# A change to a kernel

A Trainium2 kernel in Tile. Each change is traced through the code before it is run; then its result is given, and at the end why.

## The inputs

The reference program's inputs, by name, type and shape:

~~~text
x: float32 [4, 1024, 1024]
fside_BxSxS_0: float32 [4, 1024, 1024]
cond_512: float32 [4, 256]
L0_cond_w: float32 [1024]
L0_cond_u: float32 [1024]
L0_ffn_workspace: float32 [16, 1024]
L0_ffn_compete_w: float32 [16, 1024]
L0_ffn_compete_b: float32 [16]
L0_ffn_write_w: float32 [1024, 1024]
L0_ffn_write_b: float32 [1024]
L0_ffn_in_proj_w: float32 [3072, 1024]
L0_ffn_in_proj_b: float32 [3072]
L0_ffn_out_proj_w: float32 [1024, 1024]
L0_ffn_out_proj_b: float32 [1024]
L0_ffn_ig_w: float32 [1, 1024]
L0_ffn_ig_b: float32 [1]
L0_ffn_norm_pre_w: float32 [1024]
L0_ffn_norm_post_w: float32 [1024]
~~~

## The kernel

This version passes the check below. Parts that the changes do not touch are left out, as marked.

~~~python
import math
from contextlib import ExitStack
import concourse.bass as bass
import concourse.tile as tile
from concourse import mybir
from concourse.bass import ts
from concourse.masks import make_identity
from concourse._compat import with_exitstack
F32 = mybir.dt.float32
U32 = mybir.dt.uint32
AF = mybir.ActivationFunctionType
ALU = mybir.AluOpType
AX = mybir.AxisListType
PSUM = bass.MemoryType.PSUM
DRAM = bass.MemoryType.DRAM
P = 128
B, L, D = 4, 1024, 1024
S, K, NB = 16, 4, 2
H = 16
HD = D // H
NK = D // P
NT = L // P
NJ = H // 2
R = B * S
C = H * S
EPS = 1e-6
EXP_CLAMP = math.exp(30.0)
DEN_MIN = 1e-8
DEN_MAX = 3e38
GAP_MIN = 1e-9
EXP_LN_SET = 6
SCALE = 1.0 / math.sqrt(HD)
@with_exitstack
def kernel_body(
    ctx: ExitStack,
    tc: tile.TileContext,
    x: bass.AP,
    xt: bass.AP,
    ft: bass.AP,
    cond: bass.AP,
# ... lines 41 to 57 left out
    out: bass.AP,
):
    nc = tc.nc
    TD = cond.shape[1]
    dram = ctx.enter_context(tc.tile_pool(name="dram", bufs=1, space=DRAM))
    const = ctx.enter_context(tc.tile_pool(name="const", bufs=1))
    small = ctx.enter_context(tc.tile_pool(name="small", bufs=4))
    rows = [dram.tile([B * L, D], F32, name=f"rows{n}") for n in range(NB)]
    turned_rows = [dram.tile([NT, P, NK, P], F32, name=f"turned_rows{b}") for b in range(B)]
    pin = tc.keep_in_program_order
    def move(dst, src, engine=nc.sync):
        pin(engine.dma_start(dst, src))
    weights = ctx.enter_context(tc.tile_pool(name="weights", bufs=1))
    def wide(name):
        return weights.tile([P, 2, D], F32, tag="wide", bufs=9, name=name)
    def load_rows(w, n, name):
        wj = wide(name)
        move(wj, w[ts(n, 2 * P), :].rearrange("(j p) d -> p j d", p=P))
        return wj
    def load_kv(n, blk, engine=nc.sync):
        j2, w = n // 2, (wk, wv)[n % 2]
        wj = wide(f"wkv{blk}_{n}")
        move(wj, w[ts(j2, 2)].rearrange("j p k c -> p j (k c)"), engine)
        return wj.rearrange("p j (k c) -> p j k c", c=P)
    wo_next, ww_sb, wkv = [], [], []
    def load_ahead(blk, n):
        if n < 4:
            ww_sb.append(load_rows(ww, n, f"ww{blk}_{n}"))
        else:
            wkv.append(load_kv(n - 4, blk))
    def hold_clock(bank, n):
        for _ in range(n):
            pin(nc.tensor.matmul(bank, ident, npost_bc[:, :512], start=True, stop=True))
    rc_stack = ExitStack()
    rc = rc_stack.enter_context(tc.tile_pool(name="rec_const", bufs=1))
    rec_stack = ExitStack()
    rec = rec_stack.enter_context(tc.tile_pool(name="rec", bufs=1))
    rec_ps = rec_stack.enter_context(tc.tile_pool(name="rec_ps", bufs=1, space=PSUM))
    cond_sb = rec.tile([P, L], F32, tag="late_stage", bufs=1, name="cond_sb")
    cond_sb = cond_sb.rearrange("p (b n) -> p b n", n=TD)
    nc.sync.dma_start(cond_sb, cond.partition_broadcast(P))
    w_sb = rc.tile([P, NK], F32, name="w_sb")
    nc.sync.dma_start(w_sb, w_decay)
    def load(i):
        kf = rec.tile([P, L], F32, tag="kf", bufs=4, name=f"kf_{i}")
        move(kf, ft[i // NK, ts(i % NK, P), :])
        return kf
    kf = {0: load(0)}
    ident = const.tile([P, P], F32, name="ident")
    make_identity(nc, ident)
    stack = const.tile([P, S], F32, name="stack")
    nc.vector.tensor_reduce(
        stack, ident.rearrange("p (q e) -> p e q", q=4)[:, :S, :], AX.X, ALU.add
    )
    pick = const.tile([P, B, S], F32, name="pick")
    nc.vector.tensor_copy(pick, ident.rearrange("p (b c) -> p b c", b=B)[:, :, :S])
    pick = pick.rearrange("p b s -> p (b s)")
    both_halves = const.tile([P, R], F32, name="both_halves")
    nc.vector.tensor_tensor(both_halves, ident[:, :R], ident[:, R:], ALU.add)
    minus_half = const.tile([P, 1], F32, name="minus_half")
    nc.gpsimd.memset(minus_half, -0.5)
    logits = const.tile([P, L], F32, name="logits")
    nc.gpsimd.memset(logits, 0.0)
    first_row = const.tile([P, 1], F32, name="first_row")
    npost_bc = const.tile([P, D], F32, name="npost_bc")
    cb_col = const.tile([P, 1], F32, name="cb_col")
    nc.gpsimd.memset(cb_col, 0.0)
    for b in range(B):
        nc.vector.memset(first_row[32 * b : 32 * b + 32, :], float(b * L))
        nc.sync.dma_start(cb_col[32 * b : 32 * b + S, :], cb)
    npre_sb = rc.tile([P, NK], F32, name="npre_sb")
    nc.sync.dma_start(npre_sb, npre)
    cw_sb = rc.tile([P, NK, S], F32, name="cw_sb")
# ... lines 131 to 134 left out
    bq_sb = const.tile([P, NJ], F32, name="bq_sb")
    nc.sync.dma_start(bq_sb, bq)
    kv_bias = const.tile([P, NJ, 2], F32, name="kv_bias")
# ... lines 138 to 140 left out
    def load_exp_ln():
        return nc.scalar.add_instruction(
            mybir.InstLoadActFuncSet(
                name=nc.get_next_instruction_name(),
                engine=mybir.EngineType.Activation,
                act_func_set_id=EXP_LN_SET,
            )
        )
    load_exp_ln()
    def inv_rms(total, parts, n, name):
        mean = small.tile([P, n], F32, tag=f"mean{n}", name=f"mean_{name}")
        nc.vector.tensor_scalar(mean[:parts], total, 1.0 / D, EPS, ALU.mult, ALU.add)
        r = small.tile([P, n], F32, tag=f"inv{n}", name=f"inv_{name}")
        nc.gpsimd.tensor_tensor(
            r[:parts], mean[:parts], minus_half[:parts].to_broadcast([parts, n]), ALU.pow
        )
        return r
    lhs = rc.tile([P, NK + 1, 2, S], F32, name="lhs")
# ... lines 159 to 161 left out
    spread = rc.tile([P, B, 2, S], F32, name="spread")
# ... lines 163 to 167 left out
    npost_col = const.tile([P, NK], F32, name="npost_col")
    bo_col = const.tile([P, NK], F32, name="bo_col")
    cw_pad = const.tile([P, NK, 2 * S], F32, name="cw_pad")
    nc.gpsimd.memset(cw_pad, 0.0)
    cw_next = cw_pad[:, :, :S]
    wo_cw = const.tile([P, NJ, S], F32, name="wo_cw")
    u_sb = rc.tile([P, NK], F32, name="u_sb")
    nc.sync.dma_start(u_sb, u)
    decay = rc.tile([P, B, NK], F32, name="decay")
    log_gap = rc.tile([P, B, NK], F32, name="log_gap")
    clamp_gap = rc.tile([P, B, NK], F32, name="clamp_gap")
    turn = rc.tile([P, B, NK], F32, name="turn")
    gain = rc.tile([P, B], F32, name="gain")
    half_log_gain = rc.tile([P, B], F32, name="half_log_gain")
    twice_root = rc.tile([P, B], F32, name="twice_root")
    plus_half = rc.tile([P, 1], F32, name="plus_half")
    minus_ident = rc.tile([P, P], F32, name="minus_ident")
    nc.scalar.activation(w_sb, w_sb, AF.Exp)
    nc.scalar.activation(w_sb, w_sb, AF.Exp, scale=-1.0)
    tf = rc.tile([P, B], F32, name="tf")
# ... lines 188 to 191 left out
    half = rc.tile([P, B], F32, name="half")
# ... lines 193 to 203 left out
    gap = rc.tile([P, B * NK], F32, name="gap")
# ... lines 205 to 212 left out
    with rec_stack:
        columns = rec_ps.tile([P, 512], F32, tag="columns", bufs=1, name="columns")
        dec_ps = columns[:, : B * NK].rearrange("p (b k) -> p b k", k=NK)
        edges = rc.tile([P, 8, 2], F32, name="edges")
        nc.vector.tensor_copy(dec_ps, decay)
        raw = rec_ps.tile([P, L], F32, name="raw")
        HK = NK // 2
        gate = {}
        def load_gates(n):
            gate[n] = rec.tile([P, HK, L], F32, tag="gate", bufs=3, name=f"gate{n}")
            for k in range(HK):
                move(gate[n][:, k, :], xt[n // 2, ts(n % 2 * HK + k, P), :])
        def gates(n):
            pin(nc.scalar.activation(gate[n], gate[n], AF.Sigmoid))
            pin(load_exp_ln())
        def gate_of(i):
            return gate[i // HK][:, i % HK, :]
        every = slice(0, L)
        def terms_exp(i, kf, parts=(every,)):
            b, k = i // NK, i % NK
            ek = rec.tile([P, L], F32, tag="ek", bufs=2, name=f"ek_{i}")
            for part in parts:
                pin(
                    nc.scalar.activation(
                        ek[:, part], kf[:, part], AF.Exp, bias=log_gap[:, b, k : k + 1]
                    )
                )
            return ek
        def terms(i, kf, ek, parts=(every,)):
            b, k = i // NK, i % NK
            for part in parts:
                pin(
                    nc.gpsimd.tensor_scalar(
                        ek[:, part], ek[:, part], clamp_gap[:, b, k : k + 1], 0.0, ALU.min, ALU.max
                    )
                )
            ekv = rec.tile([P, L], F32, tag="ekv", bufs=2, name=f"ekv_{i}")
            for part in parts:
                pin(nc.gpsimd.tensor_tensor(ekv[:, part], ek[:, part], kf[:, part], ALU.mult))
            return ekv
        def own_exp(i, kf, own):
            pin(nc.scalar.activation(own, kf, AF.Exp, bias=u_sb[:, i % NK : i % NK + 1]))
        def scan(dst, src, i, start, back):
            dec = dec_ps[:, i // NK, i % NK : i % NK + 1].to_broadcast([P, dst.shape[1]])
            way = slice(None, None, -1) if back else slice(None)
            pin(
                nc.vector.tensor_tensor_scan(
                    dst[:, way], dec, src[:, way], start, ALU.mult, ALU.add
                )
            )
        def sums_a(i, ek, ekv, parts, own_exp, between):
            b, k = i // NK, i % NK
            both = rec.tile([P, 2, L], F32, tag="both", bufs=2, name=f"both_{i}")
            edge = edges[:, i % 8, :]
            def make_edge(n):
                pin(nc.scalar.mul(edge[:, n : n + 1], both[:, n, L - 1 : L], turn[:, b, k : k + 1]))
# ... lines 269 to 290 left out
        def den_sum(both, own):
            den = both[:, 0, :]
            pin(nc.vector.scalar_tensor_tensor(den, own, EXP_CLAMP, den, ALU.min, ALU.add))
        def own_value(i, kf, own):
            ov = rec.tile([P, L], F32, tag="ov", bufs=1, name=f"ov_{i}")
            pin(nc.vector.scalar_tensor_tensor(ov, own, EXP_CLAMP, kf, ALU.min, ALU.mult))
            return ov
        def add_negated(num_ps, src, first, halves=(0, 1)):
            for h in halves:
                pin(
                    nc.tensor.matmul(
                        num_ps[:, ts(h, 512)],
                        minus_ident,
                        src[:, ts(h, 512)],
                        start=first,
                        stop=not first,
                    )
                )
        def floor(both):
            den = both[:, 0, :]
            pin(nc.gpsimd.tensor_scalar(den, den, DEN_MAX, DEN_MIN, ALU.min, ALU.max))
        def numerator(i, both, edge):
            num = both[:, 1, :]
            scan(num, num, i, edge[:, 1:2], True)
        def numerator_half(i, both, edge, h):
            num = both[:, 1, ts(h, 512)]
            scan(num, num, i, edge[:, 1:2] if h else both[:, 1, 512:513], True)
        def guess(i, both, parts=(every,)):
            quo = rec.tile([P, L], F32, tag="quo", bufs=2, name=f"quo_{i}")
# ... lines 320 to 332 left out
        def gated(i, both, quo, part=every):
            xk = gate_of(i)[:, part]
            den = both[:, 0, part]
            pin(nc.gpsimd.tensor_tensor(den, den, quo[:, part], ALU.mult))
            pin(nc.gpsimd.tensor_tensor(xk, xk, quo[:, part], ALU.mult))
        def newton(i, both, quo, num_ps, part=every, out=None):
            b = i // NK
            pin(
                nc.vector.scalar_tensor_tensor(
                    both[:, 0, part] if out is None else out[:, part],
                    both[:, 0, part],
                    twice_root[:, b : b + 1],
                    num_ps[:, part],
                    ALU.subtract,
                    ALU.mult,
                )
            )
        def product(i, factor, engine, part=every):
            xk = gate_of(i)[:, part]
            pin(engine.tensor_tensor(xk, xk, factor[:, part], ALU.mult))
        def square(i, quo, part=every):
            pin(nc.scalar.activation(quo[:, part], gate_of(i)[:, part], AF.Square))
# ... lines 355 to 367 left out
        def turn_half(i, h):
            xk = gate_of(i)
            ptr = rec_ps.tile([P, 4, P], F32, tag="ptr", bufs=1, name=f"ptr_{i}_{h}")
            for q in range(4):
                pin(nc.tensor.transpose(ptr[:, q, :], xk[:, ts(4 * h + q, P)], ident))
            return lambda stage: pin(nc.scalar.copy(stage[:, 4 * h : 4 * h + 4, :], ptr))
        def staged(i):
            tag = "late_stage" if i % HK == 2 else "stage"
            return rec.tile([P, NT, P], F32, tag=tag, bufs=1, name=f"stage_{i}")
        def send(i, stage):
            b, k = i // NK, i % NK
            pin(
                nc.scalar.dma_start(
                    rows[0][ts(b, L), ts(k, P)].rearrange("(t p) c -> p t c", p=P), stage
                )
            )
        def store_turned(i):
            b, k = i // NK, i % NK
            move(
                turned_rows[b][:, :, k, :].rearrange("t p c -> p t c"),
                gate_of(i).rearrange("p (t c) -> p t c", c=P),
            )
        def weight_rows(j):
            return wo_next[j // 2][:, j % 2, :]
        def turn_weights(j, h):
            part = weight_rows(j)[:, ts(h, 512)]
            ptr = rec_ps.tile([P, 4, P], F32, tag="ptr", bufs=1, name=f"pwt_{j}_{h}")
            for q in range(4):
                pin(nc.tensor.transpose(ptr[:, q, :], part[:, ts(q, P)], ident))
            pin(nc.scalar.copy(part.rearrange("p (q c) -> p q c", c=P), ptr))
        def group_products(j2):
            acc = rec_ps.tile([P, 4, P], F32, tag="ptr", bufs=1, name=f"acc_{j2}")
            for n in range(2):
                for o in (0, 2, 4, 6, 1, 3, 5, 7):
                    pin(
                        nc.tensor.matmul(
                            acc[ts(o // 2, 2 * S), n, :],
                            cw_pad[:, o, :],
# ... lines 406 to 409 left out
                    )
            pin(nc.scalar.copy(wo_next[j2][:, :, :P], acc[:, :2, :]))
        def group_sums():
            pc = rec_ps.tile([P, 4, P], F32, tag="ptr", bufs=1, name="pc")[:, 0, :]
            for j in range(NJ):
                pin(
                    nc.tensor.matmul(
                        pc[:, ts(j, S)], weight_rows(j)[:, :P], stack, start=True, stop=True
                    )
                )
            pin(nc.scalar.copy(wo_cw.rearrange("p j s -> p (j s)"), pc))
        projection = []
        for j2 in range(NJ // 2):
            for n in range(4):
                projection.append(lambda j=2 * j2 + n // 2, h=n % 2: turn_weights(j, h))
            projection.append(lambda j2=j2: group_products(j2))
        projection.append(group_sums)
        N = B * NK
# ... lines 428 to 437 left out
        for i in range(N):
            past, older = i >= 1, i >= 2
            if i + 3 < N:
                kf[i + 3] = load(i + 3)
            own[i] = rec_ps.tile([P, L], F32, tag="own", bufs=1, name=f"own_{i}")
            both[i], edge[i] = sums_a(
                i,
                ek[i],
                ekv[i],
                [every] if past else halves,
                lambda: own_exp(i, kf[i], own[i]),
                lambda: gates(i // HK) if i % HK == 0 else late_copy() if late_copy else None,
            )
            late_copy = None
            if i == 0:
                move(npost_col, npost.rearrange("(k p) -> p k", p=P))
                move(bo_col, bo.rearrange("(k p) -> p k", p=P))
            if i == 3:
                move(npost_bc, npost.partition_broadcast(P))
            if i % HK == 3 and i // HK + 2 < N // HK:
                load_gates(i // HK + 2)
            if 1 <= i < 5:
                wo_next.append(load_rows(wo, i - 1, f"wp{i - 1}"))
            if N // 2 - 2 <= i < N // 2 + 8 and i % 2 == 0:
                load_ahead(0, (i - N // 2 + 2) // 2)
            if i == N - 1:
                for n in range(5, 9):
                    load_ahead(0, n)
            if older:
                now = i % HK > 0
                stage = staged(i - 2)
                for h in range(2):
                    if now:
                        copy = turn_half(i - 2, h)
                    contract(i - 2, quo[i - 2], NK, (h,))
                    if now:
                        copy(stage)
                if now:
                    send(i - 2, stage)
                else:
                    late_stage = stage
            if i >= 3 and i % HK and projection:
                projection.pop(0)()
            if past:
                gated(i - 1, both[i - 1], quo[i - 1])
            if i == HK:
                pin(
                    nc.gpsimd.tensor_tensor(
                        cw_next, cw_sb, npost_col.unsqueeze(2).to_broadcast([P, NK, S]), ALU.mult
                    )
# ... lines 488 to 491 left out
            floor(both[i])
            if past:
                newton(i - 1, both[i - 1], quo[i - 1], num_ps[i - 1])
                product(i - 1, both[i - 1][:, 0, :], nc.gpsimd)
                store_turned(i - 1)
            ov = own_value(i, kf[i], own[i])
            num_ps[i] = rec_ps.tile([P, L], F32, tag="num", bufs=1, name=f"num_{i}")
# ... lines 499 to 503 left out
            if i + 2 < N:
                ek[i + 2] = terms_exp(i + 2, kf[i + 2])
            if past:
                square(i - 1, quo[i - 1])
                contract(i - 1, gate_of(i - 1), (i - 1) % NK)
            h = i % HK - 1
            if i > HK and h in (0, 1):
                j = i - i % HK - 2
                copy = turn_half(j, h)
                def late_copy(j=j, h=h, copy=copy, stage=late_stage):
                    copy(stage)
                    if h == 1:
                        send(j, stage)
# ... lines 517 to 519 left out
        raw_sb = rec.tile([P, L], F32, tag="ov", bufs=1, name="raw_sb")
        sq = rec_ps.tile([P, L], F32, tag="own", bufs=1, name="sq")
        eps_col = rc.tile([P, 1], F32, name="eps_col")
        nc.gpsimd.memset(eps_col, EPS)
        spread_cols = spread.rearrange("p b h s -> p (b h s)")
        quo[i] = guess(i, both[i], [part for _, part in halves])
        square(i - 1, quo[i - 1])
        def contract_half(j, squares, h):
            contract(j, quo[j] if squares else gate_of(j), NK if squares else j % NK, (h,))
# ... lines 529 to 541 left out
        def spread_squares(h, part):
            pin(nc.vector.tensor_copy(raw_sb[:, part], raw[:, part]))
            pin(nc.tensor.matmul(sq[:, part], spread_cols, raw_sb[:, part], start=True, stop=True))
# ... lines 545 to 550 left out
        root = rec.tile([P, L], F32, tag="quo", bufs=2, name="root")
        square_root = rec.tile([P, L], F32, tag="ekv", bufs=2, name="square_root")
        def norm_root(part):
            pin(
                nc.scalar.activation(root[:, part], sq[:, part], AF.Ln, scale=1.0 / D, bias=eps_col)
            )
            pin(nc.scalar.activation(root[:, part], root[:, part], AF.Exp, scale=-0.5))
            pin(nc.scalar.activation(square_root[:, part], root[:, part], AF.Square))
# ... lines 559 to 577 left out
        banks = [rec_ps.tile([P, NT, P], F32, tag="num", bufs=1, name="turn")]
        banks = [
            rec_ps.tile([P, 4, P], F32, tag=tag, bufs=1, name=f"turn_{tag}")
            for tag in ("ptr", "columns")
        ] + [banks[0][:, :4, :], banks[0][:, 4:, :]]
        for n in range(4):
            for q in range(4):
                block = gate_of(i - 1 + n // 2)[:, ts(4 * (n % 2) + q, P)]
                pin(nc.tensor.transpose(banks[n][:, q, :], block, ident))
        stage_last = rec.tile([P, 2, L], F32, tag="both", bufs=2, name="stage_last")[:, 0, :]
        stage_last = stage_last.rearrange("p (t c) -> p t c", c=P)
        for j, stage in ((i - 1, staged(i - 1)), (i, stage_last)):
            for h in range(2):
                bank = banks[2 * (j - i + 1) + h]
                pin(nc.scalar.copy(stage[:, 4 * h : 4 * h + 4, :], bank))
            send(j, stage)
        hold_clock(rec_ps.tile([P, 512], F32, tag="ptr", bufs=1, name="idle"), 7)
    rc_stack.close()
    keep = ctx.enter_context(tc.tile_pool(name="keep", bufs=1))
    slots = keep.tile([R, D], F32, name="slots")
    score_bias = keep.tile([P, B, C + S], F32, name="score_bias")
    bias_rows = keep.tile([P, D], F32, name="bias_rows")
    work = ctx.enter_context(tc.tile_pool(name="work", bufs=1))
    wps = ctx.enter_context(tc.tile_pool(name="work_ps", bufs=1, space=PSUM))
    def row(name, parts=P):
        return work.tile([parts, D], F32, tag="row", bufs=5, name=name)
    def trow(name, parts=P):
        return work.tile([parts, D], F32, tag="trow", bufs=3, name=name)
    def fat(name):
        return work.tile([P, D], F32, tag="fat", bufs=2, name=name)
    def half_row(name):
        return work.tile([P, 2 * C + S], F32, tag="half", bufs=2, name=name)[:, : D // 2]
    def bank(tag, name, bufs=2):
        return wps.tile([P, 512], F32, tag=tag, bufs=bufs, name=name)
    def turned(name):
        return wps.tile([P, 4, P], F32, tag="tr", bufs=2, name=name)
    def write_slots(blk, begin_loads, early, begin):
        def small_tile(shape, name, dtype=F32):
            return small.tile(shape, dtype, tag=name, bufs=1, name=f"{name}{blk}")
        first, last = blk == 0, blk == NB - 1
        spare = [work.tile([P, 2, D], F32, tag=f"vm{n}", name=f"spare{blk}_{n}") for n in range(B)]
        got = [spare[0][:, j, :] for j in range(2)]
# ... lines 620 to 622 left out
        kv = row(f"kv{blk}")
        move(wb_bc, wb.partition_broadcast(R))
        if last:
            begin_loads()
        best = small_tile([P, 8], "best")
# ... lines 628 to 633 left out
        at = small_tile([P, K], "at")
# ... lines 635 to 640 left out
        def compact(src, name):
            pt = bank("aux", f"{name}_ps{blk}", 1)[:, :2]
            for n in range(2):
                pin(
                    nc.tensor.matmul(
                        pt[ts(n, R), :], pick, src[:, ts(n, 2)], start=True, stop=True
                    )
                )
            return pt
        if last:
            hold_clock(bank("po", "idle_topk"), 3)
        token = small_tile([P, 2], "token", U32)
        pin(nc.vector.tensor_copy(token, compact(at, "token")))
        for j in range(2):
            pin(
                nc.gpsimd.indirect_dma_start(
                    out=got[j],
                    out_offset=None,
# ... lines 659 to 668 left out
            fat(f"diag{blk}_{v}").rearrange("p (j b h s) -> p j b h s", b=B, h=2, s=S)
            for v in range(2)
        ]
        for v in range(2):
            pin(nc.gpsimd.memset(diag[v].rearrange("p j b h s -> p (j b h s)"), 0.0))
        if first:
            pin(nc.gpsimd.memset(score_bias[:, :, C:], 0.0))
            pin(nc.gpsimd.memset(bias_rows, 0.0))
        early()
        hold_clock(bank("po", f"idle_rows{blk}"), 5 if first else 1)
        mix_t = half_row(f"mix_t{blk}")
        pmix = bank("psc", f"pmix{blk}")
        for j in range(2):
            for k in range(NK):
                pin(
                    nc.tensor.matmul(
                        pmix[:, ts(k, R)],
                        got[j][:, ts(k, P)],
                        weighted[:, j, :],
                        start=(j == 0 and k == 0),
                        stop=(j == 1 and k == NK - 1),
                    )
                )
        pin(nc.scalar.copy(mix_t[:, : D // 4], pmix[:, : D // 4]))
        pin(nc.vector.tensor_copy(mix_t[:, D // 4 :], pmix[:, D // 4 :]))
        mix_t = mix_t.rearrange("p (k r) -> p k r", r=R)
        pin(nc.vector.tensor_add(slots, slots, wb_bc))
        pw = bank("po", f"pw{blk}")
        for k in range(NK):
            for h in range(2):
                pin(
                    nc.tensor.matmul(
                        pw[ts(h, R), :],
                        mix_t[:, k],
                        ww_sb[k // 2][:, k % 2, ts(h, 512)],
                        start=(k == 0),
                        stop=(k == NK - 1),
                    )
                )
        ww_sb.clear()
        for n in range(5, NJ):
            wkv.append(load_kv(n, blk))
        wq_sb = [load_rows(wq, 0, f"wq{blk}_0")]
        for h in range(2):
            part = slots[:, ts(h, 512)]
            pin(nc.vector.tensor_add(part, pw[ts(h, R), :], part))
        slots_t = half_row(f"slots_t{blk}").rearrange("p (k r) -> p k r", r=R)
        for h in range(2):
            pt = turned(f"pslots{blk}_{h}").rearrange("p q c -> p (q c)")[:, : 4 * R]
            part = slice(4 * h, 4 * h + 4)
            for k in range(4):
                pin(
                    nc.tensor.transpose(pt[:, ts(k, R)], slots[:, ts(4 * h + k, P)], ident[:R, :R])
                )
            pin(
# ... lines 724 to 731 left out
        pin(nc.scalar.activation(junk, slots, AF.Square, accum_out=total))
        mean = small_tile([R, 1], "slot_mean")
        pin(nc.vector.tensor_scalar(mean, total, 1.0 / D, EPS, ALU.mult, ALU.add))
        inv = small_tile([R, 1], "slot_inv")
        pin(nc.gpsimd.tensor_tensor(inv, mean, minus_half[:R], ALU.pow))
        inv_kv = small_tile([P, 1], "inv_kv")
        pin(nc.vector.tensor_scalar_mul(inv_kv[:R], inv, SCALE))
        pin(nc.vector.tensor_copy(inv_kv[R:], inv))
        pkv = [bank("psc", f"pkv{blk}_{g}") for g in range(2)]
        def kv_part(j2):
            for k in range(NK):
                for v in range(2):
                    pin(
                        nc.tensor.matmul(
                            pkv[j2 // 2][ts(v, R), ts(j2 % 2, 2 * P)],
                            slots_t[:, k, :],
                            wkv[2 * j2 + v][:, :, k, :],
                            start=(k == 0),
                            stop=(k == NK - 1),
                        )
                    )
        def kv_copy(g):
            dst = kv[:, ts(g, 512)]
            if g == 0:
                pin(nc.vector.tensor_scalar_mul(dst, pkv[g], inv_kv))
            else:
                pin(nc.scalar.mul(dst, pkv[g], inv_kv))
        def kv_turn(g):
            pt = turned(f"pkv_t{blk}_{g}")
            for q in range(4):
                pin(nc.tensor.transpose(pt[:, q, :], kv[:, ts(4 * g + q, P)], ident))
            part = slice(4 * g, 4 * g + 4)
            pt = pt.rearrange("p q (v b s) -> p q v b s", v=2, s=S)
            for v in range(2):
                for h in range(2):
                    half = slice(h * HD, (h + 1) * HD)
                    pin(
                        nc.vector.tensor_tensor(
                            diag[v][half, part, :, h, :],
                            pt[half, :, v],
                            kv_bias[half, part, v : v + 1]
                            .unsqueeze(3)
# ... lines 774 to 793 left out
        km = work.tile([P, B, NK, C + S], F32, tag="km", name=f"km{blk}")
# ... lines 795 to 848 left out
        vmc = work.tile([P, B, 2, S], F32, tag="vmc", name=f"vmc{blk}")
        for b in range(B):
            vm.append(work.tile([P, 2, D], F32, tag=f"vm{b}", name=f"vm{blk}_{b}"))
            for c in range(2):
                if first and b == 0 and c == 1:
                    pb = bank("aux", "pboc", 1)
                    for k in range(NK):
                        pin(
                            nc.tensor.matmul(
                                pb[:, :S],
                                bo_col[:, k : k + 1].to_broadcast([P, P]),
# ... lines 860 to 864 left out
                    bo_cw = small_tile([P, S], "bo_cw")
                    nc.gpsimd.memset(bo_cw, 0.0)
                    pin(nc.scalar.copy(bo_cw[:S, :], pb[:S, :S]))
                for h in range(2):
                    pm = bank("po", f"pv{blk}_{b}_{c}_{h}")
                    for q in range(4):
                        j = 4 * c + q
                        pin(
                            nc.tensor.matmul(
                                pm[ts(q, 2 * S), :],
                                values[:, j, ts(b, 2 * S)],
# ... lines 876 to 881 left out
                    if c == 0:
                        pin(nc.vector.tensor_add(dst, pm, bias_rows[:, ts(h, 512)]))
                    else:
                        pin(nc.scalar.copy(dst, pm))
        if not last:
            pc = bank("aux", "pvc", 1)
            for b in range(B):
                for c in range(2):
                    for q in range(4):
                        j = 4 * c + q
                        pin(
                            nc.tensor.matmul(
                                pc[ts(q, 2 * S), ts(2 * b + c, S)],
                                values[:, j, ts(b, 2 * S)],
# ... lines 896 to 904 left out
                )
            )
            pin(nc.vector.tensor_copy(vmc[:, :, 1], pc[:, :, 1]))
        return vm, vmc
    def attention(blk):
        last = blk == NB - 1
        N = B * NT
        junk = logits if last else fat(f"junk{blk}")
        y, xin, xt_g, psc, two, inv, lgs = {}, {}, {}, {}, {}, {}, {}
        lg_ps, maps = {}, {}
        def load(g):
            r = slice(g * P, (g + 1) * P)
            y[g] = row(f"y{blk}_{g}")
            move(y[g], rows[blk][r, :])
            if not last:
                xt_g[g] = trow(f"xt{g}").rearrange("p (k c) -> p k c", c=P)
                move(xt_g[g], turned_rows[g // NT][g % NT])
        def turn_rows(g):
            ptr = [turned(f"ptr{g}_{h}") for h in range(2)]
            for h in range(2):
                for q in range(4):
                    pin(nc.tensor.transpose(ptr[h][:, q, :], y[g][:, ts(4 * h + q, P)], ident))
            xt_g[g] = trow(f"xt{blk}_{g}").rearrange("p (k c) -> p k c", c=P)
            return [
                lambda h=h: pin(nc.scalar.copy(xt_g[g][:, 4 * h : 4 * h + 4, :], ptr[h]))
                for h in range(2)
            ]
        def scores(g):
            n = C if last else C + S
            psc[g] = bank("psc", f"psc{blk}_{g}")
            for k in range(NK):
                pin(
                    nc.tensor.matmul(
                        psc[g][:, :n],
                        xt_g[g][:, k, :],
                        maps["km"][:, g // NT, k, :n],
                        start=(k == 0),
                        stop=(k == NK - 1),
                    )
                )
        def softmax(g):
            n = f"{blk}_{g}"
            two[g] = work.tile([P, 2 * C + S], F32, tag="half", bufs=2, name=f"e{n}")
            e = two[g][:, :C]
            w = C if last else C + S
            pin(nc.vector.tensor_add(two[g][:, :w], psc[g][:, :w], score_bias[:, g // NT, :w]))
            e3 = e.rearrange("p (h s) -> p h s", s=S)
            mx = small.tile([P, H], F32, tag="mx", name=f"mx{n}")
            pin(nc.vector.tensor_reduce(mx, e3, AX.X, ALU.max))
            pin(
                nc.vector.tensor_tensor(
                    e3, e3, mx.unsqueeze(2).to_broadcast([P, H, S]), ALU.subtract
                )
            )
            pin(nc.scalar.activation(e, e, AF.Exp))
        def softmax_sum(g):
            n = f"{blk}_{g}"
            e = two[g][:, :C]
            e3 = e.rearrange("p (h s) -> p h s", s=S)
            den = small.tile([P, H], F32, tag="den", name=f"den{n}")
            pin(nc.vector.tensor_reduce(den, e3, AX.X, ALU.add))
            pin(nc.vector.reciprocal(den, den))
            pin(
                nc.gpsimd.tensor_tensor(
                    e3, e3, den.unsqueeze(2).to_broadcast([P, H, S]), ALU.mult
                )
            )
        def turn_weights(g):
            if last:
                pet = bank(("aux", "lg")[g % 2], f"pet{blk}_{g}", 1)[:, :C]
            else:
                pet = turned(f"pet{blk}_{g}").rearrange("p q c -> p (q c)")[:, :C]
            pet = pet.rearrange("p (q c) -> p q c", c=P)
            for h in range(2):
                pin(nc.tensor.transpose(pet[:, h, :], two[g][:, ts(h, P)], ident))
            pin(nc.scalar.copy(two[g][:, C + S :].rearrange("p (h t) -> p h t", h=2), pet))
        def output(g):
            b = g // NT
            vm = maps["vm"][b]
            et = two[g][:, C + S :]
            for h in range(2):
                po = bank("po", f"po{blk}_{g}_{h}")
                for c in range(2):
                    pin(
                        nc.tensor.matmul(
                            po,
                            et[:, ts(c, P)],
                            vm[:, c, ts(h, 512)],
                            start=(c == 0),
                            stop=(c == 1),
                        )
                    )
                half = y[g][:, ts(h, 512)]
                pin(nc.vector.tensor_add(half, po, half))
            if last:
                return
            pc = bank("aux", f"poc{g}", 1)[:, :S]
            for c in range(2):
                pin(
                    nc.tensor.matmul(
                        pc,
                        et[:, ts(c, P)],
                        maps["vmc"][:, b, c, :],
                        start=(c == 0),
                        stop=(c == 1),
                    )
                )
            lgs[g] = small.tile([P, S], F32, tag="lgs", name=f"lgs{g}")
            pin(nc.vector.tensor_add(lgs[g], pc, two[g][:, C : C + S]))
        def square_sum(src, name):
            total = small.tile([P, 1], F32, tag="total", name=f"total_{name}")
            pin(nc.scalar.activation(junk, src, AF.Square, accum_out=total))
            return total
        def inverse_root(total, name):
            mean = small.tile([P, 1], F32, tag="mean", name=f"mean_{name}")
            pin(nc.vector.tensor_scalar(mean, total, 1.0 / D, EPS, ALU.mult, ALU.add))
            r = small.tile([P, 1], F32, tag="inv", bufs=6, name=f"inv{name}")
            pin(nc.gpsimd.tensor_tensor(r, mean, minus_half, ALU.pow))
            return r
        def norm(g):
            inv[g] = inverse_root(square_sum(y[g], f"{blk}_{g}"), f"{blk}_{g}")
            pin(nc.vector.scalar_tensor_tensor(y[g], y[g], inv[g], npost_bc, ALU.mult, ALU.mult))
            if not last:
                move(rows[blk + 1][g * P : (g + 1) * P, :], y[g])
        def norm_last(g):
            total = square_sum(y[g], f"{blk}_{g}")
            z = row(f"z{blk}")
            for h in range(2):
                part = ts(h, 512)
                pin(nc.vector.tensor_tensor(z[:, part], y[g][:, part], npost_bc[:, part], ALU.mult))
                if h == (not last):
                    inv[g] = inverse_root(total, f"{blk}_{g}")
            if last:
                for h in range(2):
                    part = ts(h, 512)
                    pin(
                        nc.vector.scalar_tensor_tensor(
                            y[g][:, part], z[:, part], inv[g], xin[g][:, part], ALU.mult, ALU.add
                        )
                    )
                    move(out[g // NT, ts(g % NT, P), part], y[g][:, part])
                return
            total = square_sum(z, f"n{g}")
            pin(nc.scalar.mul(y[g], z, inv[g]))
            move(rows[blk + 1][g * P : (g + 1) * P, :], y[g])
            for _ in range(2):
                pin(nc.vector.tensor_tensor(total, total, inv[g], ALU.mult))
            next_logits(g, inverse_root(total, f"n{g}"))
        def next_logits(g, r):
            pin(
                nc.vector.scalar_tensor_tensor(
                    lgs[g], lgs[g], inv[g], r.to_broadcast([P, S]), ALU.mult, ALU.mult
                )
            )
        def turn_logits(g):
            b, t = g // NT, g % NT
            part = slice(32 * b, 32 * b + S)
            if t % 4 == 0:
                lg_ps[b, t // 4] = bank("lg", f"lg{g}", 1)
            lg = lg_ps[b, t // 4]
            pin(nc.tensor.transpose(lg[:S, ts(t % 4, P)], lgs[g], ident))
            if t % 4 == 3:
                pin(
                    nc.scalar.activation(
                        logits[part, ts(t // 4, 512)], lg[:S, :], AF.Identity, bias=cb_col[:S]
                    )
                )
        def begin_loads():
            for g in range(3):
                load(g)
        def early():
            if last:
                for g in range(2):
                    for copy in turn_rows(g):
                        copy()
        def begin(km):
            maps["km"] = km
            scores(0)
            softmax(0)
            softmax_sum(0)
        def run(vm, vmc):
            maps["vm"], maps["vmc"] = vm, vmc
            turn_weights(0)
            for g in range(N + 1):
                here, next_, past = g < N, g + 1 < N, g > 0
                if g + 3 < N:
                    load(g + 3)
                if here and last:
                    xin[g] = fat(f"xin{g}")
                    move(xin[g], x[g // NT, ts(g % NT, P), :])
                if not last and 4 <= g < 4 + 2 * 9 and g % 2 == 0:
                    load_ahead(blk + 1, (g - 4) // 2)
                if past and here and not last:
                    total_n = square_sum(y[g - 1], f"n{g - 1}")
                if next_:
                    scores(g + 1)
                    turn = last and g + 2 < N
                    if turn:
                        copies = turn_rows(g + 2)
                        copies[0]()
                    softmax(g + 1)
                    if turn:
                        copies[1]()
                if past and next_ and not last:
                    inv_n = inverse_root(total_n, f"n{g - 1}")
                if next_:
                    softmax_sum(g + 1)
                if past and here and last:
                    pin(nc.gpsimd.tensor_add(y[g - 1], y[g - 1], xin[g - 1]))
                    move(out[(g - 1) // NT, ts((g - 1) % NT, P), :], y[g - 1])
                if next_ and past and not last:
                    next_logits(g - 1, inv_n)
                if here:
                    output(g)
                if past and not last:
                    if here and not next_:
                        next_logits(g - 1, inverse_root(total_n, f"n{g - 1}"))
                    turn_logits(g - 1)
                    if here and not next_:
                        hold_clock(bank("po", "idle_norm"), 4)
                if next_:
                    turn_weights(g + 1)
                if here:
                    (norm if next_ else norm_last)(g)
        return begin_loads, early, begin, run
    for b in range(B):
        move(slots[ts(b, S), :], space)
    for blk in range(NB):
        begin_loads, early, begin, run = attention(blk)
        run(*write_slots(blk, begin_loads, early, begin))
def kernel(**inputs):
    import numpy as _np
    import concourse.bacc as _bacc
    import concourse.tile as _tile
    from concourse import mybir as _mybir
    from concourse.bass_utils import run_bass_kernel_spmd as _run
    a = {n: _np.asarray(v) for n, v in inputs.items()}
    cols = lambda v: v.reshape(-1, P).T
    pairs = lambda w: w.reshape(NJ, P, NK, P).transpose(0, 3, 2, 1)
    proj, pbias = a["L0_ffn_in_proj_w"], a["L0_ffn_in_proj_b"]
    laid = {
        "x": a["x"],
        "xt": a["x"].transpose(0, 2, 1),
        "ft": a["fside_BxSxS_0"].transpose(0, 2, 1),
        "cond": a["cond_512"],
# ... lines 1150 to 1169 left out
    for name, v in laid.items():
        v = _np.ascontiguousarray(v)
        arrays[f"in_{name}_dram"] = v
        args.append(
            nc.dram_tensor(
                f"in_{name}_dram", v.shape, _mybir.dt.from_np(v.dtype), kind="ExternalInput"
            ).ap()
        )
    args.append(nc.dram_tensor("out_0_dram", (B, L, D), _mybir.dt.float32, kind="ExternalOutput").ap())
# ... lines 1179 to 1183 left out
~~~

## The check

Each version is built for the chip and then run in the instruction-level simulator with its race detector on. The run must end, and the outputs must be finite and agree with the reference within bounds. A version can fail by a data race, a semaphore race, a deadlock, NaN or inf, wrong values, a read of memory that it has not written, or a refusal by the build. The simulator fills memory that was never written with NaN and refuses most reads of bytes that still belong to an earlier tile. Tile gives a tile its slot at its first write; tiles of one tag take their slots in the order in which the code first writes them, while other ready work may be reordered; a deadlock over slots is found when the kernel is built.

## Change 1, to the kernel above

~~~diff
--- before.py
+++ after.py
@@ -8,6 +8,7 @@
 from concourse._compat import with_exitstack
 F32 = mybir.dt.float32
 U32 = mybir.dt.uint32
+U16 = mybir.dt.uint16
 AF = mybir.ActivationFunctionType
 ALU = mybir.AluOpType
 AX = mybir.AxisListType
@@ -64,12 +65,13 @@
     small = ctx.enter_context(tc.tile_pool(name="small", bufs=4))
     rows = [dram.tile([B * L, D], F32, name=f"rows{n}") for n in range(NB)]
     turned_rows = [dram.tile([NT, P, NK, P], F32, name=f"turned_rows{b}") for b in range(B)]
+    planes = dram.tile([B * L, 2, D], U16, name="planes")
     pin = tc.keep_in_program_order
     def move(dst, src, engine=nc.sync):
         pin(engine.dma_start(dst, src))
     weights = ctx.enter_context(tc.tile_pool(name="weights", bufs=1))
     def wide(name):
-        return weights.tile([P, 2, D], F32, tag="wide", bufs=9, name=name)
+        return weights.tile([P, 2, D], F32, tag="wide", bufs=8, name=name)
     def load_rows(w, n, name):
         wj = wide(name)
         move(wj, w[ts(n, 2 * P), :].rearrange("(j p) d -> p j d", p=P))
@@ -458,10 +460,10 @@
                 load_gates(i // HK + 2)
             if 1 <= i < 5:
                 wo_next.append(load_rows(wo, i - 1, f"wp{i - 1}"))
-            if N // 2 - 2 <= i < N // 2 + 8 and i % 2 == 0:
+            if N // 2 - 2 <= i < N // 2 + 6 and i % 2 == 0:
                 load_ahead(0, (i - N // 2 + 2) // 2)
             if i == N - 1:
-                for n in range(5, 9):
+                for n in range(4, 8):
                     load_ahead(0, n)
             if older:
                 now = i % HK > 0
@@ -606,7 +608,7 @@
     def fat(name):
         return work.tile([P, D], F32, tag="fat", bufs=2, name=name)
     def half_row(name):
-        return work.tile([P, 2 * C + S], F32, tag="half", bufs=2, name=name)[:, : D // 2]
+        return work.tile([P, 2 * C + S], F32, tag="half", bufs=3, name=name)[:, : D // 2]
     def bank(tag, name, bufs=2):
         return wps.tile([P, 512], F32, tag=tag, bufs=bufs, name=name)
     def turned(name):
@@ -675,7 +677,7 @@
             pin(nc.gpsimd.memset(score_bias[:, :, C:], 0.0))
             pin(nc.gpsimd.memset(bias_rows, 0.0))
         early()
-        hold_clock(bank("po", f"idle_rows{blk}"), 5 if first else 1)
+        hold_clock(bank("po", f"idle_rows{blk}"), 5)
         mix_t = half_row(f"mix_t{blk}")
         pmix = bank("psc", f"pmix{blk}")
         for j in range(2):
@@ -706,7 +708,7 @@
                     )
                 )
         ww_sb.clear()
-        for n in range(5, NJ):
+        for n in range(4, NJ):
             wkv.append(load_kv(n, blk))
         wq_sb = [load_rows(wq, 0, f"wq{blk}_0")]
         for h in range(2):
@@ -911,7 +913,7 @@
         N = B * NT
         junk = logits if last else fat(f"junk{blk}")
         y, xin, xt_g, psc, two, inv, lgs = {}, {}, {}, {}, {}, {}, {}
-        lg_ps, maps = {}, {}
+        lg_ps, maps, pair = {}, {}, {}
         def load(g):
             r = slice(g * P, (g + 1) * P)
             y[g] = row(f"y{blk}_{g}")
@@ -919,16 +921,31 @@
             if not last:
                 xt_g[g] = trow(f"xt{g}").rearrange("p (k c) -> p k c", c=P)
                 move(xt_g[g], turned_rows[g // NT][g % NT])
-        def turn_rows(g):
-            ptr = [turned(f"ptr{g}_{h}") for h in range(2)]
-            for h in range(2):
-                for q in range(4):
-                    pin(nc.tensor.transpose(ptr[h][:, q, :], y[g][:, ts(4 * h + q, P)], ident))
-            xt_g[g] = trow(f"xt{blk}_{g}").rearrange("p (k c) -> p k c", c=P)
-            return [
-                lambda h=h: pin(nc.scalar.copy(xt_g[g][:, 4 * h : 4 * h + 4, :], ptr[h]))
-                for h in range(2)
-            ]
+        def load_turned(g):
+            pair[g] = weights.tile([P, 2, D], F32, tag="wide", bufs=8, name=f"pair{g}")
+            pair[g] = pair[g].bitcast(U16)[:, 0, :].rearrange("p (n c) -> p n c", c=P)
+            pin(
+                nc.scalar.dma_start_transpose(
+                    pair[g], planes[ts(g, P)].rearrange("r h d -> r (h d)")
+                )
+            )
+        def merge(g):
+            xt = trow(f"xt{blk}_{g}")
+            pin(
+                nc.scalar.copy(
+                    xt.bitcast(U16).rearrange("p (n h) -> p h n", h=2),
+                    pair[g].rearrange("p (h k) c -> p h (k c)", h=2),
+                )
+            )
+            xt_g[g] = xt.rearrange("p (k c) -> p k c", c=P)
+        def split(g):
+            two_planes = work.tile([P, 2, D], U16, tag="planes", name=f"planes{g}")
+            pin(
+                nc.scalar.copy(
+                    two_planes, y[g].bitcast(U16).rearrange("p (d h) -> p h d", h=2)
+                )
+            )
+            move(planes[ts(g, P)], two_planes)
         def scores(g):
             n = C if last else C + S
             psc[g] = bank("psc", f"psc{blk}_{g}")
@@ -944,7 +961,7 @@
                 )
         def softmax(g):
             n = f"{blk}_{g}"
-            two[g] = work.tile([P, 2 * C + S], F32, tag="half", bufs=2, name=f"e{n}")
+            two[g] = work.tile([P, 2 * C + S], F32, tag="half", bufs=3, name=f"e{n}")
             e = two[g][:, :C]
             w = C if last else C + S
             pin(nc.vector.tensor_add(two[g][:, :w], psc[g][:, :w], score_bias[:, g // NT, :w]))
@@ -970,10 +987,7 @@
                 )
             )
         def turn_weights(g):
-            if last:
-                pet = bank(("aux", "lg")[g % 2], f"pet{blk}_{g}", 1)[:, :C]
-            else:
-                pet = turned(f"pet{blk}_{g}").rearrange("p q c -> p (q c)")[:, :C]
+            pet = turned(f"pet{blk}_{g}").rearrange("p q c -> p (q c)")[:, :C]
             pet = pet.rearrange("p (q c) -> p q c", c=P)
             for h in range(2):
                 pin(nc.tensor.transpose(pet[:, h, :], two[g][:, ts(h, P)], ident))
@@ -1072,60 +1086,62 @@
         def begin_loads():
             for g in range(3):
                 load(g)
+                if last:
+                    load_turned(g)
         def early():
             if last:
-                for g in range(2):
-                    for copy in turn_rows(g):
-                        copy()
+                for g in range(3):
+                    merge(g)
+                    if g < 2:
+                        load_turned(g + 3)
         def begin(km):
             maps["km"] = km
-            scores(0)
-            softmax(0)
-            softmax_sum(0)
+            for g in range(2):
+                scores(g)
+                softmax(g)
+                softmax_sum(g)
         def run(vm, vmc):
             maps["vm"], maps["vmc"] = vm, vmc
-            turn_weights(0)
-            for g in range(N + 1):
-                here, next_, past = g < N, g + 1 < N, g > 0
+            for g in range(N):
+                ahead, end, past = g + 2 < N, g == N - 1, g > 0
+                turn_weights(g)
                 if g + 3 < N:
                     load(g + 3)
-                if here and last:
+                if last:
                     xin[g] = fat(f"xin{g}")
                     move(xin[g], x[g // NT, ts(g % NT, P), :])
-                if not last and 4 <= g < 4 + 2 * 9 and g % 2 == 0:
+                elif 4 <= g < 4 + 2 * 8 and g % 2 == 0:
                     load_ahead(blk + 1, (g - 4) // 2)
-                if past and here and not last:
+                if past and not last:
                     total_n = square_sum(y[g - 1], f"n{g - 1}")
-                if next_:
-                    scores(g + 1)
-                    turn = last and g + 2 < N
-                    if turn:
-                        copies = turn_rows(g + 2)
-                        copies[0]()
-                    softmax(g + 1)
-                    if turn:
-                        copies[1]()
-                if past and next_ and not last:
+                if ahead:
+                    scores(g + 2)
+                    softmax(g + 2)
+                if past and not last:
+                    split(g - 1)
                     inv_n = inverse_root(total_n, f"n{g - 1}")
-                if next_:
-                    softmax_sum(g + 1)
-                if past and here and last:
-                    pin(nc.gpsimd.tensor_add(y[g - 1], y[g - 1], xin[g - 1]))
-                    move(out[(g - 1) // NT, ts((g - 1) % NT, P), :], y[g - 1])
-                if next_ and past and not last:
+                if last and g + 3 < N:
+                    merge(g + 3)
+                    if g + 5 < N:
+                        load_turned(g + 5)
+                if ahead:
+                    softmax_sum(g + 2)
+                if past and last:
+                    finish(g - 1)
+                if past and not last:
                     next_logits(g - 1, inv_n)
-                if here:
-                    output(g)
+                output(g)
                 if past and not last:
-                    if here and not next_:
-                        next_logits(g - 1, inverse_root(total_n, f"n{g - 1}"))
                     turn_logits(g - 1)
-                    if here and not next_:
-                        hold_clock(bank("po", "idle_norm"), 4)
-                if next_:
-                    turn_weights(g + 1)
-                if here:
-                    (norm if next_ else norm_last)(g)
+                if end and not last:
+                    hold_clock(bank("po", "idle_norm"), 4)
+                (norm_last if end else norm)(g)
+            if not last:
+                turn_logits(N - 1)
+                split(N - 1)
+        def finish(g):
+            pin(nc.gpsimd.tensor_add(y[g], y[g], xin[g]))
+            move(out[g // NT, ts(g % NT, P), :], y[g])
         return begin_loads, early, begin, run
     for b in range(B):
         move(slots[ts(b, S), :], space)
~~~

### Trace

1. The hunks in order.
- `U16` is defined.
- New DRAM tile `planes` [4096, 2, 1024] U16; tag "wide" bufs 9 to 8.
- Recurrence loop: `load_ahead(0, n)` for n 0..3 in the loop, n 4..7 at i = 31.
- Tag "half" bufs 2 to 3 (`half_row`, `softmax`).
- `hold_clock` count 5 in both blocks.
- `load_kv` for n 4..7 after `ww_sb.clear()`.
- `turn_rows` replaced by `load_turned` (transposing DMA into a "wide" tile), `merge` (ScalarE copy into "trow"), `split` (ScalarE copy into tag "planes", store to `planes`).
- `pet` always from tag "tr".
- `begin_loads`, `early`, `begin`, `run`: look-ahead of two, new `finish`.

2. "wide" slots in block 0. `wo_next` takes 4 at i = 1..4. The condition `14 <= i < 22`, even i, gives n = 0, 1, 2, 3: ww, 8 live. At i = 31, kv0..3 need the `wo_next` slots. `projection` has 21 entries, popped at i = 3, 5, 6, 7, and three per group of four; the 21st falls at i = 30. The printed readers finish before i = 31. After `ww_sb.clear()`, kv4..7 take the four ww slots. `wq0` is the ninth tile and waits for a kv slot, which `kv_part(0)` frees; it needs only `slots_t` and kv0, kv1. Later wq loads are in lines left out. No cycle in the printed lines.

3. "wide" slots in block 1, which is `last`. During run 0, g = 4, 6, ..., 18 gives n = 0..7: ww0..3 and kv0..3, 8 live tiles, all slots. Then `write_slots(1)` runs `if last: begin_loads()`, which for g = 0 calls `load(0)` and `load_turned(0)`. `pair0` is `tag="wide", bufs=8`, the ninth live tile. It needs a release. Which of the eight is released first? ww tiles are read by the `pw` matmuls, kv tiles by `kv_part`, later still. So `pair0`'s first write waits on the last `pw` matmul reading ww0 (k = 1).

4. What do those `pw` matmuls need? They read `mix_t[:, k]`. `mix_t[:, : D // 4]` is written by `pin(nc.scalar.copy(mix_t[:, : D // 4], pmix[:, : D // 4]))`; with R = 64, columns 0..255 are k = 0..3, so ww0's readers (k = 0, 1) need this ScalarE copy. The DMA `pin(nc.scalar.dma_start_transpose(pair[g], ...))` is issued from the ScalarE queue, pinned, and earlier in program order than that copy. Also `early()` comes before it: `merge(0)` is a pinned ScalarE copy reading `pair0`, an engine instruction ahead of the `mix_t` copy on the same engine. The Trainium skill, "PSUM — Partial Sum Buffer", states the ScalarE queue is strict FIFO. Chain: pair0 DMA waits for a "wide" slot; the slot waits on `pw` matmul; `pw` waits on the `mix_t` ScalarE copy; that copy is pinned behind `merge(0)`; `merge(0)` waits on pair0. That is a cycle.

5. Does any line free a slot outside the cycle? Count again: `load_ahead` range `4 <= g < 4 + 2 * 8`, even g: 4, 6, 8, 10, 12, 14, 16, 18, eight calls. `bufs=8`. Before the change nine slots held nine tiles and nothing else used the tag before `pw`. Now five pairs (0..2 in `begin_loads`, 3 and 4 in `early`) are written before `pw`, with at least three wanted at once, and zero slots free. The lines left out between 620 and 668 build `got`, `best`, `at`, and do not read ww or wkv tiles in any printed call; `wkv` is read only in `kv_part`, after `slots_t`, which needs `pw`. The cycle rests on `pin` keeping program order among ScalarE instructions, as the name `keep_in_program_order` says. Even without the pin on merge, tiles of one tag are first written in code order; that alone would let `mix_t` go first only if the scheduler could move it past pinned `merge(0)`. The pins forbid it.

6. A second route to the same cycle: `early()` runs `merge(0..2)` into "trow" (bufs 3), fine on its own, and `hold_clock` and `pmix` on TensorE do not depend on it. `pw` waits for `mix_t`; the vector half of `mix_t` (k = 4..7) completes, but k = 0 is issued first and matmuls run in order. No `pw` matmul starts.

7. Legality of new operands. The Trainium skill, "DMA: Bandwidth & Descriptors", states that a DMA transpose must come from SP or ACT, write SBUF, and use 2-byte elements. `nc.scalar`, SBUF `pair`, 2-byte U16: the first two hold; the page lists bf16 and fp16 for the dtype, so U16 may be refused by the builder, a possible earlier refusal. `pair[g].bitcast(U16)[:, 0, :]` is [128, 2048] as [128, 16, 128]; source [128, 2048]: counts agree. In these ScalarE copies of U16, values below 65536 are exact.

8. Space. "wide" drops 8 KiB per partition. "half" adds 528 × 4 = 2112 bytes; "planes" adds 2 × 1024 × 2 = 4096 bytes. Net 6208 − 8192, a decrease. PSUM: no new tags.

9. `planes` reads and writes. `split(g - 1)` for g = 1..31 and `split(N - 1)` cover rows 0..4095 in block 0, each after `norm` of that g has finished `y`. At g = 31, `y[30]` holds one of five "row" slots: y28..y31 range plus `z`; y[g-1] live with g..g+3 is five tiles, as with `square_sum(y[g - 1])` before. `load(g + 3)` needs y[g-2] freed, last read by `split(g - 2)` in the prior trip. It closes. `merge` layout: pair index n = h·8 + k, column r; output element (k, r, h) interleaves low and high halves, which rebuilds fp32.

10. "half" with bufs 3: `mix_t`, `slots_t`, then two0, two1 in `begin`; `mix_t` is free after `pw`. In `run`, two[g], two[g+1], two[g+2] are three live; two[g-1] was last read in `output(g - 1)`. That fits. `finish(30)` runs at g = 31; tile 31 is stored by `norm_last`.

11. Weighing. The values and coverage hold. The slot cycle of steps 3 to 5 is certain on every schedule: eight "wide" slots are full at the start of block 1 and `pair0` precedes their release on the ScalarE queue. A builder refusal of the U16 transpose is only possible. The build should report a deadlock over "wide" slots.

Verdict before the run: it deadlocks (chance of passing: 5 in 100).

### Result

The version deadlocked.

~~~text
DeadlockException: Deadlock detected!
Tile pair0_4594 (needed by I-4595, InstDmaTransposeAnt from kernel.py::928) is waiting for a slot of tag 'wide' of pool 'weights' (bufs=8); all of that tag's slots are held by wkv1_0_3423, wkv1_1_3545, wkv1_2_3665, wkv1_3_3787, ww1_0_2939, ww1_1_3061, ww1_2_3181, ww1_3_3303.
If the tiles on a line above must be live at the same time, raise bufs= for their tag or give some of them another tag.
  line 1195, in kernel: with _tile.TileContext(nc) as tc:
~~~

## Trying a fix

Steps 3 to 5 found this: `pair0` is the ninth live tile on the eight slots held by ww1_0..3 and wkv1_0..3. Preloading five weights leaves three slots for `pair0` to `pair2`; the loads after `ww_sb.clear()` must then start at the first missing `wkv`.

~~~diff
--- before.py
+++ after.py
@@ -709,5 +709,5 @@
                 )
         ww_sb.clear()
-        for n in range(4, NJ):
+        for n in range(len(wkv), NJ):
             wkv.append(load_kv(n, blk))
         wq_sb = [load_rows(wq, 0, f"wq{blk}_0")]
@@ -1111,5 +1111,5 @@
                     xin[g] = fat(f"xin{g}")
                     move(xin[g], x[g // NT, ts(g % NT, P), :])
-                elif 4 <= g < 4 + 2 * 8 and g % 2 == 0:
+                elif 4 <= g < 4 + 2 * 5 and g % 2 == 0:
                     load_ahead(blk + 1, (g - 4) // 2)
                 if past and not last:
~~~

Four `ww`, one `wkv` and three pairs fill eight slots. `merge(0)` and `merge(1)` free slots for pairs 3 and 4, which leave six for later weights. Weight order in left-out lines could need more, `wkv` is likely cleared between blocks, and the third early "trow" tile could expose another wait. Space does not grow. These risks are moderate, so a pass is somewhat more likely than not. Chance of passing: 62 in 100.

The patched version passed the check.

The pass confirms that five preloaded weights and three pairs fit eight slots, and that the order of the left-out weight loads, at which the forecast guessed, brings no deadlock; the patched version was not run on a chip. The patch cures the fault for the check. It gives up the early loads of `wkv1_1` to `wkv1_3`, which now follow `ww_sb.clear()`. Neither hunk was tested alone.

## Why change 1 failed

The deciding rule comes from the message: a tile waits while all slots of its tag are held. The wait cannot end where each release depends on something pinned behind the waiting write on its own engine. The kernel before the change filled all nine of its slots too, but its printed lines of `write_slots` write no "wide" tile before `pw`, so nothing there waited for a release.

On a chip. The build stops while the instructions are being ordered, so no program exists and nothing reaches a chip.

The trace in hindsight. The verdict was right. Step 3 counted eight live "wide" tiles and named the ninth; step 4 closed the cycle through the pinned ScalarE copy into `mix_t`. A clause of step 6 is false: the VectorE half of `mix_t` does not complete. Both copies read `pmix`, a single PSUM bank, and Tile serializes two engines on one bank of a tensor, so the VectorE copy waits behind the stuck ScalarE copy. The step's conclusion, that no `pw` matmul starts, stands. The U16 doubt of step 7 is settled for the build and simulator: the patched version keeps every `load_turned` call. Step 2 rested on left-out wq loads, and no deadlock came of them. Step 5 assumed that the left-out parts of `write_slots` free no ww or wkv tile; the holder list agrees. Steps 8 to 10 fit the patched version, which keeps those lines.

To carry over. When a new tile joins a tag that prefetched tiles already fill, count the holders at its first write. Then check whether the instructions that release them depend, directly or through other instructions, on that write or on something pinned behind it on the same engine.
